# A change to a kernel

A Trainium2 kernel in Tile for eight cores. Each change is traced through the code before it is run; then its result is given, and at the end why.

## The inputs

From the reference program:

~~~python
kernel_name = 'mk_seq_preln_d1_jaxref_r4_3f6865'
~~~

The reference program's inputs, by name, type and shape, before any split over the cores:

~~~text
L0_attn_x: bfloat16 [8, 1024, 256]
L0_attn_Wq: bfloat16 [256, 256]
L0_attn_bq: bfloat16 [256]
L0_attn_Wk: bfloat16 [256, 256]
L0_attn_bk: bfloat16 [256]
L0_attn_Wv: bfloat16 [256, 256]
L0_attn_bv: bfloat16 [256]
L0_attn_Wo: bfloat16 [256, 256]
L0_attn_bo: bfloat16 [256]
L0_attn_dp_w1: bfloat16 [256, 128]
L0_attn_dp_b1: bfloat16 [128]
L0_attn_ln_g: bfloat16 [128]
L0_attn_ln_b: bfloat16 [128]
L0_attn_dp_w2: bfloat16 [128, 1]
L0_attn_dp_b2: bfloat16 [1]
L0_attn_g_w1: bfloat16 [1, 16]
L0_attn_g_b1: bfloat16 [16]
L0_attn_g_w2: bfloat16 [16, 1]
L0_attn_g_b2: bfloat16 [1]
L0_ffn_gate_w: bfloat16 [8, 256]
L0_ffn_gate_bias: bfloat16 [8]
L0_ffn_w1: bfloat16 [8, 128, 256]
L0_ffn_w2: bfloat16 [8, 256, 128]
L0_ffn_w3: bfloat16 [8, 128, 256]
L0_ffn_shared_gate_w: bfloat16 [256, 256]
L0_ffn_shared_up_w: bfloat16 [256, 256]
L0_ffn_shared_down_w: bfloat16 [256, 256]
~~~

## The kernel

This version passes the check below. Lines that stand in the diff are not repeated here, as marked.

~~~python
import concourse.bass as bass
import concourse.tile as tile
from concourse import mybir
from concourse.kernels.custom_comms.mesh import tile_mesh_allgather_device
from concourse.masks import make_identity
BF = mybir.dt.bfloat16
HF = mybir.dt.float16
F32 = mybir.dt.float32
ACTF = mybir.ActivationFunctionType
ALU = mybir.AluOpType
AX = mybir.AxisListType
S = 1024
E = 256
NB = 8
H = 16
EPS = 1e-5
# ... lines 17 to 23 stand in the diff
    a = {k[len("L0_attn_"):]: v[:] for k, v in ins.items() if k.startswith("L0_attn_")}
    f = {k[len("L0_ffn_"):]: v[:] for k, v in ins.items() if k.startswith("L0_ffn_")}
    V, G, A, T = nc.vector, nc.gpsimd, nc.scalar, nc.tensor
    with (
# ... lines 28 to 44 stand in the diff
            return t
        def bcast(eng, name, n, src):
# ... lines 47 to 140 stand in the diff
        hn = bp.tile([128, NB, 128], HF, name="hn")
# ... lines 142 to 148 stand in the diff
            V.tensor_tensor(hb, p[:, 256:384], bvh[:, 256:384], ALU.add)
            V.tensor_tensor(vtmp[:, b, :], p[:, 0:256], bvh[:, 0:256], ALU.add)
            st = wp.tile([128, 6], F32, name="sth", bufs=4)
            V.bn_stats(out=st[:], in_=hb)
            V.bn_aggr(out=mvh[:, b, :], in_=st[:])
        def gate_path():
            r = rstd_of(mvh[:, :, 1], 8, "rh")
            for b in range(NB):
                V.tensor_scalar(hn[:, b, :], hbs[:, b, :], mvh[:, b, 0:1], r[:, b:b + 1], ALU.subtract, ALU.mult)
            hg = wp.tile([128, NB, 128], HF, name="hg", bufs=1)
            V.tensor_tensor(hg[:], hn[:], lng[:, None, :].to_broadcast([128, NB, 128]), ALU.mult)
            V.tensor_tensor(hg[:], hg[:], lnb[:, None, :].to_broadcast([128, NB, 128]), ALU.add)
            hgel = wp.tile([128, NB, 128], HF, name="hgel", bufs=1)
            A.activation(hgel[:], hg[:], ACTF.Gelu)
            V.tensor_tensor(hgel[:], hgel[:], dpw2[:, None, :].to_broadcast([128, NB, 128]), ALU.mult)
            dr = wp.tile([128, NB], F32, name="dr", bufs=1)
            V.tensor_reduce(dr[:], hgel[:], AX.X, ALU.add)
            V.tensor_scalar(dr[:], dr[:], dpb2[:, 0:1], None, ALU.add)
            g1 = wp.tile([128, NB, 16], F32, name="g1", bufs=1)
            V.tensor_tensor(g1[:], dr[:, :, None].to_broadcast([128, NB, 16]), gw1[:, None, :].to_broadcast([128, NB, 16]), ALU.mult)
            V.tensor_tensor(g1[:], g1[:], gb1[:, None, :].to_broadcast([128, NB, 16]), ALU.add)
            g2 = wp.tile([128, NB, 16], F32, name="g2", bufs=1)
            A.activation(g2[:], g1[:], ACTF.Gelu)
# ... lines 172 to 378 stand in the diff
~~~

## The check

Each version is built for the chip and then run in the instruction-level simulator with its race detector on. The run must end, and the outputs must be finite and agree with the reference within bounds. A version can fail by a data race, a semaphore race, a deadlock, NaN or inf, wrong values, a read of memory that it has not written, or a refusal by the build. The simulator fills memory that was never written with NaN and refuses most reads of bytes that still belong to an earlier tile. Tile gives a tile its slot at its first write; tiles of one tag take their slots in the order in which the code first writes them, while other ready work may be reordered; a deadlock over slots is found when the kernel is built. The race detector takes semaphore waits and drains, with what follows from them, as order. Queue order serves between TensorE's matmuls and transposes, except in the row-tile case below; on another engine it does not order a compute instruction's write after an earlier compute instruction's read, whatever the distance. It also counts as data races, when nothing orders them, two engines on one PSUM bank and 32-partition quadrant, reads included; two matmuls from different row tiles of one tiling mode into one bank and quadrant; and two Pool instructions in which different Q7 cores both read or both write the same 16 partitions, the cores being counted from each operand's start partition. A wait on an engine's compute instruction covers its earlier compute instructions. Most reads of SBUF or PSUM bytes last written under another tensor's name are refused, padding included.

## Change 1, to the kernel above

~~~diff
--- before.py
+++ after.py
@@ -17,7 +17,18 @@
 SHIFT = 24.0
 GROUPS = [list(range(8))]
 def input_shard_spec():
-    return {"L0_attn_x": (("core_a", "core_b", "hbm"), None, None)}
+    w = ("core_a", "core_b", "hbm")
+    return {
+        "L0_attn_x": (w, None, None),
+        "L0_ffn_w1": (w, None, None),
+        "L0_ffn_w2": (w, None, None),
+        "L0_ffn_w3": (w, None, None),
+        "L0_ffn_shared_gate_w": (w, None),
+        "L0_ffn_shared_up_w": (w, None),
+        "L0_ffn_shared_down_w": (w, None),
+    }
+CHUNKS = [(0, 2), (2, 2), (4, 2), (6, 1), (7, 1)]
+LAG = 2
 def kernel(tc, ins, outs):
     nc = tc.nc
     out = outs[0]
@@ -28,17 +39,19 @@
         tc.sbuf_pool(name="const", bufs=1) as cp,
         tc.sbuf_pool(name="big", bufs=1) as bp,
         tc.sbuf_pool(name="work", bufs=2) as wp,
-        tc.sbuf_pool(name="pp", bufs=10) as ppool,
+        tc.sbuf_pool(name="pp", bufs=16) as ppool,
+        tc.tile_pool(name="dr", bufs=2, space=bass.MemoryType.DRAM) as drp,
         tc.psum_pool(name="ps_s", bufs=2) as ps_s,
         tc.psum_pool(name="ps_o", bufs=1) as ps_o,
-        tc.psum_pool(name="ps_m", bufs=3) as ps_m,
+        tc.psum_pool(name="ps_f", bufs=2) as ps_f,
+        tc.psum_pool(name="ps_a", bufs=1) as ps_a,
     ):
-        def misc(shape, dt=F32, name="m"):
-            return ps_m.tile(shape, dt, name=name, tag="m")
+        def pf(shape, dt=F32):
+            return ps_f.tile(shape, dt, name="pf", tag="pf")
+        def pa(shape, dt=F32):
+            return ps_a.tile(shape, dt, name="pa", tag="pa")
         x_sb = bp.tile([128, NB, E], BF, name="x_sb")
         xr = a["x"][0].rearrange("(b p) e -> p b e", p=128)
-        nc.sync.dma_start(out=x_sb[:, 0:4, :], in_=xr[:, 0:4, :])
-        nc.scalar.dma_start(out=x_sb[:, 4:8, :], in_=xr[:, 4:8, :])
         def load(eng, name, shape, src):
             t = cp.tile(shape, BF, name=name)
             eng.dma_start(out=t[:], in_=src)
@@ -47,94 +60,100 @@
             t = cp.tile([128, n], BF, name=name)
             eng.dma_start(out=t[:], in_=src.partition_broadcast(128))
             return t
+        SY, AC = nc.sync, nc.scalar
+        SY.dma_start(out=x_sb[:, 0:2, :], in_=xr[:, 0:2, :])
+        wk = load(AC, "wk", [128, 2, E], a["Wk"].rearrange("(k p) d -> p k d", p=128))
+        wq = load(SY, "wq", [128, 2, E], a["Wq"].rearrange("(k p) d -> p k d", p=128))
+        AC.dma_start(out=x_sb[:, 2:8, :], in_=xr[:, 2:8, :])
+        bk = load(SY, "bk", [128, 2], a["bk"].rearrange("(c p) -> p c", p=128))
+        bq = load(SY, "bq", [128, 2], a["bq"].rearrange("(c p) -> p c", p=128))
+        wvh = cp.tile([128, 2, 384], BF, name="wvh")
+        AC.dma_start(out=wvh[:, :, 256:384], in_=a["dp_w1"].rearrange("(k p) d -> p k d", p=128))
+        SY.dma_start(out=wvh[:, :, 0:256], in_=a["Wv"].rearrange("(k p) d -> p k d", p=128))
+        bvh = cp.tile([128, 384], BF, name="bvh")
+        SY.dma_start(out=bvh[:, 256:384], in_=a["dp_b1"].partition_broadcast(128))
+        SY.dma_start(out=bvh[:, 0:256], in_=a["bv"].partition_broadcast(128))
+        w1n = load(SY, "w1n", [128, E], f["w1"][0])
+        w3n = load(SY, "w3n", [128, E], f["w3"][0])
+        w2n = load(SY, "w2n", [128, 2, 128], f["w2"][0].rearrange("(j p) f -> p j f", p=128))
+        shn = cp.tile([96, E], BF, name="shn")
+        for i, n_ in enumerate(("shared_gate_w", "shared_up_w", "shared_down_w")):
+            SY.dma_start(out=shn[32 * i:32 * i + 32, :], in_=f[n_])
+        lng = bcast(SY, "lng", 128, a["ln_g"])
+        lnb = bcast(SY, "lnb", 128, a["ln_b"])
+        dpw2 = bcast(SY, "dpw2", 128, a["dp_w2"].rearrange("h o -> (h o)"))
+        dpb2 = bcast(SY, "dpb2", 1, a["dp_b2"])
+        gw1 = bcast(SY, "gw1", 16, a["g_w1"].rearrange("o h -> (o h)"))
+        gb1 = bcast(SY, "gb1", 16, a["g_b1"])
+        gw2 = bcast(SY, "gw2", 16, a["g_w2"].rearrange("h o -> (h o)"))
+        gb2 = bcast(SY, "gb2", 1, a["g_b2"])
+        bo = bcast(SY, "bo", E, a["bo"])
+        wo = load(SY, "wo", [128, 2, E], a["Wo"].rearrange("(k p) d -> p k d", p=128))
+        gbias = bcast(SY, "gbias", 8, f["gate_bias"])
+        gwn = load(SY, "gwn", [8, E], f["gate_w"])
+        mhalf = cp.tile([128, 8], F32, name="mhalf")
+        G.memset(mhalf[:], -0.5)
         ident = cp.tile([128, 128], BF, name="ident")
         make_identity(nc, ident[:])
         identh = cp.tile([128, 128], HF, name="identh")
-        V.tensor_copy(identh[:], ident[:])
-        wvh = cp.tile([128, 2, 384], BF, name="wvh")
-        wq = load(nc.sync, "wq", [128, 2, E], a["Wq"].rearrange("(k p) d -> p k d", p=128))
-        wk = load(nc.scalar, "wk", [128, 2, E], a["Wk"].rearrange("(k p) d -> p k d", p=128))
-        nc.sync.dma_start(out=wvh[:, :, 256:384], in_=a["dp_w1"].rearrange("(k p) d -> p k d", p=128))
-        nc.scalar.dma_start(out=wvh[:, :, 0:256], in_=a["Wv"].rearrange("(k p) d -> p k d", p=128))
-        bvh = cp.tile([128, 384], BF, name="bvh")
-        nc.sync.dma_start(out=bvh[:, 256:384], in_=a["dp_b1"].partition_broadcast(128))
-        bq = load(nc.sync, "bq", [128, 2], a["bq"].rearrange("(c p) -> p c", p=128))
-        bk = load(nc.sync, "bk", [128, 2], a["bk"].rearrange("(c p) -> p c", p=128))
-        lng = bcast(nc.sync, "lng", 128, a["ln_g"])
-        lnb = bcast(nc.sync, "lnb", 128, a["ln_b"])
-        dpw2 = bcast(nc.sync, "dpw2", 128, a["dp_w2"].rearrange("h o -> (h o)"))
-        dpb2 = bcast(nc.sync, "dpb2", 1, a["dp_b2"])
-        gw1 = bcast(nc.sync, "gw1", 16, a["g_w1"].rearrange("o h -> (o h)"))
-        gb1 = bcast(nc.sync, "gb1", 16, a["g_b1"])
-        gw2 = bcast(nc.sync, "gw2", 16, a["g_w2"].rearrange("h o -> (h o)"))
-        gb2 = bcast(nc.sync, "gb2", 1, a["g_b2"])
-        nc.sync.dma_start(out=bvh[:, 0:256], in_=a["bv"].partition_broadcast(128))
-        bo = bcast(nc.sync, "bo", E, a["bo"])
-        wo = load(nc.sync, "wo", [128, 2, E], a["Wo"].rearrange("(k p) d -> p k d", p=128))
-        gbias = bcast(nc.sync, "gbias", 8, f["gate_bias"])
-        gwn = load(nc.sync, "gwn", [8, E], f["gate_w"])
-        w1n = load(nc.gpsimd, "w1n", [128, 8, E], f["w1"].rearrange("e f d -> f e d"))
-        w3n = load(nc.gpsimd, "w3n", [128, 8, E], f["w3"].rearrange("e f d -> f e d"))
-        w2n = load(nc.gpsimd, "w2n", [128, 8, 2, 128], f["w2"].rearrange("e (j p) f -> p e j f", p=128))
-        sgn = load(nc.gpsimd, "sgn", [128, 2, E], f["shared_gate_w"].rearrange("(k p) d -> p k d", p=128))
-        sun = load(nc.gpsimd, "sun", [128, 2, E], f["shared_up_w"].rearrange("(k p) d -> p k d", p=128))
-        sdn = load(nc.gpsimd, "sdn", [128, 2, E], f["shared_down_w"].rearrange("(k p) d -> p k d", p=128))
-        hm = cp.tile([128, 8], F32, name="hm")
+        G.tensor_copy(identh[:], ident[:])
+        nshift = cp.tile([128, 1], F32, name="nshift")
+        G.memset(nshift[:], -SHIFT)
+        hm = cp.tile([128, 8, 256], HF, name="hm")
         G.memset(hm[:], 1.0)
-        G.affine_select(out=hm[:], in_=hm[:], pattern=[[-16, 8]], compare_op=ALU.is_ge, fill=0.0, base=0, channel_multiplier=1)
-        G.affine_select(out=hm[:], in_=hm[:], pattern=[[16, 8]], compare_op=ALU.is_ge, fill=0.0, base=15, channel_multiplier=-1)
-        sel = cp.tile([128, 8, 128], BF, name="sel")
-        G.memset(sel[:], 1.0)
-        G.affine_select(out=sel[:], in_=sel[:], pattern=[[-1, 8], [0, 128]], compare_op=ALU.is_equal, fill=0.0, base=0, channel_multiplier=1)
+        G.affine_select(out=hm[:], in_=hm[:], pattern=[[-16, 8], [0, 256]], compare_op=ALU.is_ge, fill=0.0, base=0, channel_multiplier=1)
+        G.affine_select(out=hm[:], in_=hm[:], pattern=[[16, 8], [0, 256]], compare_op=ALU.is_ge, fill=0.0, base=15, channel_multiplier=-1)
         low8 = cp.tile([128, 8, 8], F32, name="low8")
         up8 = cp.tile([128, 8, 8], F32, name="up8")
         for t_, sgn_ in ((low8, 1), (up8, -1)):
             G.memset(t_[:], 1.0)
             G.affine_select(out=t_[:], in_=t_[:], pattern=[[sgn_, 8], [-sgn_, 8]], compare_op=ALU.is_gt, fill=0.0, base=0, channel_multiplier=0)
-        nshift = cp.tile([128, 1], F32, name="nshift")
-        G.memset(nshift[:], -SHIFT)
-        mhalf = cp.tile([128, 8], F32, name="mhalf")
-        G.memset(mhalf[:], -0.5)
+        bqf = cp.tile([128, 2], F32, name="bqf")
+        bkf = cp.tile([128, 2], F32, name="bkf")
+        gb2f = cp.tile([128, 1], F32, name="gb2f")
         def rstd_of(var, n, name):
             r = wp.tile([128, n], F32, name=name)
             ve = wp.tile([128, n], F32, name=name + "e")
             V.tensor_scalar(ve[:], var, EPS, None, ALU.add)
             G.tensor_tensor(r[:], ve[:], mhalf[:, 0:n], ALU.pow)
             return r
-        xn = bp.tile([128, NB, E], HF, name="xn")
         xnT = bp.tile([128, 2, S], HF, name="xnT")
-        for half in range(2):
-            mv = wp.tile([128, 4, 2], F32, name="mv")
-            for b4 in range(4):
-                b = half * 4 + b4
+        kT = bp.tile([128, 2, S], HF, name="kT")
+        qm = [bp.tile([128, 8, S], HF, name=f"qm{c}") for c in range(2)]
+        def unit(u, on_act):
+            t0 = u * 256
+            mv = wp.tile([128, 2, 2], F32, name="mv")
+            for bi in range(2):
                 st = wp.tile([128, 6], F32, name="st", bufs=4)
-                V.bn_stats(out=st[:], in_=x_sb[:, b, :])
-                V.bn_aggr(out=mv[:, b4, :], in_=st[:])
-            rs = rstd_of(mv[:, :, 1], 4, "rs")
-            for b4 in range(4):
-                b = half * 4 + b4
-                V.tensor_scalar(xn[:, b, :], x_sb[:, b, :], mv[:, b4, 0:1], rs[:, b4:b4 + 1], ALU.subtract, ALU.mult)
+                V.bn_stats(out=st[:], in_=x_sb[:, 2 * u + bi, :])
+                V.bn_aggr(out=mv[:, bi, :], in_=st[:])
+            rs = rstd_of(mv[:, :, 1], 2, "rs")
+            xn = wp.tile([128, 2, E], HF, name="xn")
+            for bi in range(2):
+                V.tensor_scalar(xn[:, bi, :], x_sb[:, 2 * u + bi, :], mv[:, bi, 0:1], rs[:, bi:bi + 1], ALU.subtract, ALU.mult)
+            pt = pf([128, 2, 256], HF)
             for j in range(2):
-                pt = misc([128, 512], HF, "pt")
-                for b4 in range(4):
-                    b = half * 4 + b4
-                    T.transpose(pt[:, b4 * 128:(b4 + 1) * 128], xn[:, b, j * 128:(j + 1) * 128], identh[:])
-                A.copy(xnT[:, j, half * 512:(half + 1) * 512], pt[:])
-        kT = bp.tile([128, 2, S], HF, name="kT")
-        qT = bp.tile([128, 2, S], HF, name="qT")
-        qm = [bp.tile([128, 8, S], HF, name=f"qm{c}") for c in range(2)]
-        bqf = cp.tile([128, 2], F32, name="bqf")
-        bkf = cp.tile([128, 2], F32, name="bkf")
-        V.tensor_copy(bqf[:], bq[:])
-        V.tensor_copy(bkf[:], bk[:])
-        def proj(w, bias, dst, c, half):
-            p = misc([128, 512], F32, "pq")
-            for k in range(2):
-                T.matmul(p[:], w[:, k, c * 128:(c + 1) * 128], xnT[:, k, half * 512:(half + 1) * 512], start=(k == 0), stop=(k == 1))
-            V.tensor_scalar(dst[:, c, half * 512:(half + 1) * 512], p[:], bias[:, c:c + 1], None, ALU.add)
-        def qmask(c, lo, hi, eng):
-            for h in range(8):
-                eng.tensor_scalar(qm[c][:, h, lo:hi], qT[:, c, lo:hi], hm[:, h:h + 1], None, ALU.mult)
+                for bi in range(2):
+                    T.transpose(pt[:, j, bi * 128:(bi + 1) * 128], xn[:, bi, j * 128:(j + 1) * 128], identh[:])
+            if on_act:
+                A.copy(xnT[:, :, t0:t0 + 256], pt[:])
+            else:
+                V.tensor_copy(xnT[:, :, t0:t0 + 256], pt[:])
+            for w, bias, is_k in ((wk, bkf, True), (wq, bqf, False)):
+                p = pf([128, 2, 256], F32)
+                for c in range(2):
+                    for k in range(2):
+                        T.matmul(p[:, c, :], w[:, k, c * 128:(c + 1) * 128], xnT[:, k, t0:t0 + 256], start=(k == 0), stop=(k == 1))
+                q = None if is_k else wp.tile([128, 2, 256], HF, name="q")
+                for c in range(2):
+                    dst = kT[:, c, t0:t0 + 256] if is_k else q[:, c, :]
+                    if on_act and is_k:
+                        A.activation(dst, p[:, c, :], ACTF.Identity, bias=bias[:, c:c + 1])
+                    else:
+                        V.tensor_scalar(dst, p[:, c, :], bias[:, c:c + 1], None, ALU.add)
+                if not is_k:
+                    for c in range(2):
+                        V.tensor_tensor(qm[c][:, :, t0:t0 + 256], q[:, c, None, :].to_broadcast([128, 8, 256]), hm[:], ALU.mult)
         vp = bp.tile([128, NB, H, 17], HF, name="vp")
         gate = bp.tile([128, NB], F32, name="gate")
         vtmp = bp.tile([128, NB, 256], HF, name="vtmp")
@@ -142,7 +161,7 @@
         hbs = bp.tile([128, NB, 128], F32, name="hbs")
         mvh = bp.tile([128, NB, 2], F32, name="mvh")
         def vh_block(b):
-            p = misc([128, 384], F32, "pvh")
+            p = pf([128, 384], F32)
             for k in range(2):
                 T.matmul(p[:], xnT[:, k, b * 128:(b + 1) * 128], wvh[:, k, :], start=(k == 0), stop=(k == 1))
             hb = hbs[:, b, :]
@@ -172,207 +191,230 @@
             V.tensor_tensor(g2[:], g2[:], gw2[:, None, :].to_broadcast([128, NB, 16]), ALU.mult)
             g3 = wp.tile([128, NB], F32, name="g3", bufs=1)
             V.tensor_reduce(g3[:], g2[:], AX.X, ALU.add)
-            gb2f = wp.tile([128, 1], F32, name="gb2f", bufs=1)
-            V.tensor_copy(gb2f[:], gb2[:])
             A.activation(gate[:], g3[:], ACTF.Tanh, bias=gb2f[:])
-            G.memset(vp[:, :, :, 16:17], 1.0)
             for b in range(NB):
                 V.tensor_scalar(vp[:, b, :, 0:16], vtmp[:, b, :].rearrange("p (h d) -> p h d", d=16), gate[:, b:b + 1], None, ALU.mult)
-        w1T = bp.tile([128, 2, 8, 128], BF, name="w1T")
-        w3T = bp.tile([128, 2, 8, 128], BF, name="w3T")
-        w2T = bp.tile([128, 8, 256], BF, name="w2T")
-        sgT = bp.tile([128, 2, 256], BF, name="sgT")
-        suT = bp.tile([128, 2, 256], BF, name="suT")
-        sdT = bp.tile([128, 2, 256], BF, name="sdT")
+        wmine = bp.tile([128, 960], BF, name="wmine")
+        wall = bp.tile([128, 8, 960], BF, name="wall")
         gwT = bp.tile([128, 2, 8], BF, name="gwT")
-        def tr_group(srcs, dst, eng):
-            p = misc([128, 512], BF, "ptw")
-            for i, s_ in enumerate(srcs):
+        def weight_prep():
+            p = pa([128, 960], BF)
+            for i, s_ in enumerate([w1n[:, 0:128], w1n[:, 128:256], w3n[:, 0:128], w3n[:, 128:256], w2n[:, 0, :], w2n[:, 1, :]]):
                 T.transpose(p[:, i * 128:(i + 1) * 128], s_, ident[:])
-            if eng is A:
-                A.copy(dst, p[:])
-            else:
-                eng.tensor_copy(dst, p[:])
-        def weight_prep(eng):
-            for src, dst in ((w1n, w1T), (w3n, w3T)):
-                for j in range(2):
-                    for e0 in range(0, 8, 4):
-                        tr_group([src[:, e, j * 128:(j + 1) * 128] for e in range(e0, e0 + 4)],
-                                 dst[:, j, e0:e0 + 4, :].rearrange("p e f -> p (e f)"), eng)
-            for e0 in range(0, 8, 2):
-                tr_group([w2n[:, e, j, :] for e in (e0, e0 + 1) for j in range(2)],
-                         w2T[:, e0:e0 + 2, :].rearrange("p e d -> p (e d)"), eng)
-            for src, dst in ((sgn, sgT), (sun, suT), (sdn, sdT)):
-                tr_group([src[:, k, j * 128:(j + 1) * 128] for j in range(2) for k in range(2)],
-                         dst[:].rearrange("p j f -> p (j f)"), eng)
-            p = misc([128, 2, 8], BF, "ptg")
             for j in range(2):
-                T.transpose(p[:, j, :], gwn[:, j * 128:(j + 1) * 128], ident[0:8, 0:8])
-            V.tensor_copy(gwT[:], p[:])
-        xb = bp.tile([128, NB, E], F32, name="xb")
-        x2 = xb
+                T.transpose(p[:, 768 + j * 96:768 + (j + 1) * 96], shn[:, j * 128:(j + 1) * 128], ident[0:96, 0:96])
+            V.tensor_copy(wmine[:], p[:])
+            tile_mesh_allgather_device(tc, wall[:], wmine[:], "R p f -> S p R f", replica_groups=GROUPS)
+            p2 = pa([128, 2, 8], BF)
+            for j in range(2):
+                T.transpose(p2[:, j, :], gwn[:, j * 128:(j + 1) * 128], ident[0:8, 0:8])
+            V.tensor_copy(gwT[:], p2[:])
+        def up_w(e, which, j):
+            if e < 8:
+                o = which * 256 + j * 128
+                return wall[:, e, o:o + 128]
+            k = e - 8
+            o = 768 + j * 96 + which * 32
+            return wall[:, 4 * k:4 * k + 4, o:o + 32]
+        def down_w(e):
+            if e < 8:
+                return wall[:, e, 512:768]
+            o = 768 + (e - 8) * 96 + 64
+            return wall[:, :, o:o + 32]
+        x2 = bp.tile([128, NB, E], F32, name="x2")
         oT = bp.tile([128, 2, S], HF, name="oT")
         fin = bp.tile([128, NB, E], BF, name="fin")
-        def attn(i):
-            q0 = i * 256
+        def tiles_of(ci):
+            qb0, nqb = CHUNKS[ci]
             for c in range(2):
-                ob = ps_o.tile([128, 2, 8, 17], F32, name="ob")
-                first = [True]
-                def pv(pt, kb, heads, w, qbs):
-                    for hi, h in enumerate(heads):
-                        for qi, qb in enumerate(qbs):
-                            T.matmul(ob[:, qb, h, :], pt[:, hi, qi * 128:(qi + 1) * 128], vp[:, kb, c * 8 + h, :],
-                                     start=first[0], stop=(kb == 2 * i + qb), skip_group_check=True)
-                            first[0] = False
-                for kb in range(2 * i + 2):
-                    if kb <= 2 * i:
-                        groups, w, qbs, qs = ([0, 1, 2, 3], [4, 5, 6, 7]), 256, (0, 1), q0
-                    else:
-                        groups, w, qbs, qs = (list(range(8)),), 128, (1,), q0 + 128
-                    for hs in groups:
-                        n = len(hs)
-                        s = ps_s.tile([128, n, w], F32, name="s", tag="s")
-                        per = 512 // w
-                        for h0 in range(0, n, per):
-                            T.matmul(s[:, h0:h0 + per, :], kT[:, c, kb * 128:(kb + 1) * 128],
-                                     qm[c][:, hs[h0]:hs[h0] + per, qs:qs + w], start=True, stop=True)
-                        p = ppool.tile([128, n, w], BF, name="p", tag="p")
-                        A.activation(p[:], s[:], ACTF.Exp, bias=nshift[:], scale=0.25)
-                        if kb >= 2 * i:
-                            G.affine_select(out=p[:, :, 0:128], in_=p[:, :, 0:128], pattern=[[0, n], [1, 128]],
-                                            compare_op=ALU.is_ge, fill=0.0, base=0, channel_multiplier=-1)
-                        pv(p, kb, hs, w, qbs)
-                rc = wp.tile([128, 2, 8], F32, name="rc")
+                for kb in range(qb0 + nqb):
+                    skip = max(0, kb - qb0)
+                    w = (nqb - skip) * 128
+                    per = 1024 // w
+                    for h0 in range(0, 8, per):
+                        yield (ci, c, kb, skip, w, list(range(h0, h0 + per)))
+        def qk_exp(t):
+            ci, c, kb, skip, w, hs = t
+            qb0, nqb = CHUNKS[ci]
+            qs = (qb0 + skip) * 128
+            n = len(hs)
+            s = ps_s.tile([128, n, w], F32, name="s", tag="s")
+            per = 512 // w
+            for h0 in range(0, n, per):
+                T.matmul(s[:, h0:h0 + per, :], kT[:, c, kb * 128:(kb + 1) * 128],
+                         qm[c][:, hs[h0]:hs[h0] + per, qs:qs + w], start=True, stop=True)
+            p = ppool.tile([128, n, w], BF, name="p", tag="p")
+            A.activation(p[:], s[:], ACTF.Exp, bias=nshift[:], scale=0.25)
+            if kb >= qb0:
+                G.affine_select(out=p[:, :, 0:128], in_=p[:, :, 0:128], pattern=[[0, n], [1, 128]],
+                                compare_op=ALU.is_ge, fill=0.0, base=0, channel_multiplier=-1)
+            return p
+        obs = {}
+        def pv(t, p):
+            ci, c, kb, skip, w, hs = t
+            qb0, nqb = CHUNKS[ci]
+            first = (ci, c) not in obs
+            if first:
+                obs[(ci, c)] = ps_o.tile([128, nqb, 8, 17], F32, name="ob", tag="ob")
+            ob = obs[(ci, c)]
+            for hi, h in enumerate(hs):
+                for qi in range(nqb - skip):
+                    qb = qi + skip
+                    T.matmul(ob[:, qb, h, :], p[:, hi, qi * 128:(qi + 1) * 128], vp[:, kb, c * 8 + h, :],
+                             start=first, stop=(kb == qb0 + qb), skip_group_check=True)
+                    first = False
+            if kb == qb0 + nqb - 1 and hs[-1] == 7:
+                rc = wp.tile([128, nqb, 8], F32, name="rc")
                 V.reciprocal(rc[:], ob[:, :, :, 16])
-                on = wp.tile([128, 2, 8, 16], HF, name="on")
-                V.tensor_tensor(on[:], ob[:, :, :, 0:16], rc[:, :, :, None].to_broadcast([128, 2, 8, 16]), ALU.mult)
-                pt = misc([128, 256], HF, "pto")
-                for qb in range(2):
+                on = wp.tile([128, nqb, 8, 16], HF, name="on")
+                V.tensor_tensor(on[:], ob[:, :, :, 0:16], rc[:, :, :, None].to_broadcast([128, nqb, 8, 16]), ALU.mult)
+                pt = pa([128, nqb * 128], HF)
+                for qb in range(nqb):
                     T.transpose(pt[:, qb * 128:(qb + 1) * 128], on[:, qb].rearrange("p h d -> p (h d)"), identh[:])
-                V.tensor_copy(oT[:, c, q0:q0 + 256], pt[:])
-        def post(i):
-            q0 = i * 256
-            mv = wp.tile([128, 2, 2], F32, name="mv2")
-            for qb in range(2):
-                b = 2 * i + qb
-                p = misc([128, E], F32, "pwo")
+                V.tensor_copy(oT[:, c, qb0 * 128:(qb0 + nqb) * 128], pt[:])
+                return c == 1
+            return False
+        def post(ci):
+            qb0, nqb = CHUNKS[ci]
+            n = nqb * 128
+            mv = wp.tile([128, nqb, 2], F32, name="mv2")
+            for qb in range(nqb):
+                b = qb0 + qb
+                p = pa([128, E], F32)
                 for c in range(2):
                     T.matmul(p[:], oT[:, c, b * 128:(b + 1) * 128], wo[:, c, :], start=(c == 0), stop=(c == 1))
-                V.tensor_tensor(x2[:, b, :], p[:], xb[:, b, :], ALU.add)
+                V.tensor_tensor(x2[:, b, :], p[:], x2[:, b, :], ALU.add)
                 st = wp.tile([128, 6], F32, name="st2", bufs=4)
                 V.bn_stats(out=st[:], in_=x2[:, b, :])
                 V.bn_aggr(out=mv[:, qb, :], in_=st[:])
-            rs = rstd_of(mv[:, :, 1], 2, "rs2")
-            yn = wp.tile([128, 2, E], HF, name="yn")
-            for qb in range(2):
-                V.tensor_scalar(yn[:, qb, :], x2[:, 2 * i + qb, :], mv[:, qb, 0:1], rs[:, qb:qb + 1], ALU.subtract, ALU.mult)
-            pt = misc([128, 2, 256], HF, "pty")
+                yield
+            rs = rstd_of(mv[:, :, 1], nqb, "rs2")
+            yn = wp.tile([128, nqb, E], HF, name="yn")
+            for qb in range(nqb):
+                V.tensor_scalar(yn[:, qb, :], x2[:, qb0 + qb, :], mv[:, qb, 0:1], rs[:, qb:qb + 1], ALU.subtract, ALU.mult)
+            pt = pa([128, 2, n], HF)
             for j in range(2):
-                for qb in range(2):
+                for qb in range(nqb):
                     T.transpose(pt[:, j, qb * 128:(qb + 1) * 128], yn[:, qb, j * 128:(j + 1) * 128], identh[:])
-            yT = wp.tile([128, 2, 256], HF, name="yT")
+            yT = wp.tile([128, 2, n], HF, name="yT")
             V.tensor_copy(yT[:], pt[:])
-            pl = misc([128, 2, 8], F32, "plg")
-            for qb in range(2):
+            yield
+            pl = pa([128, nqb, 8], F32)
+            for qb in range(nqb):
                 for j in range(2):
                     T.matmul(pl[:, qb, :], yT[:, j, qb * 128:(qb + 1) * 128], gwT[:, j, :], start=(j == 0), stop=(j == 1))
-            sg = wp.tile([128, 2, 8], F32, name="sg")
+            sg = wp.tile([128, nqb, 8], F32, name="sg")
             A.activation(sg[:], pl[:], ACTF.Tanh, scale=0.5)
             V.tensor_scalar(sg[:], sg[:], 0.5, 0.5, ALU.mult, ALU.add)
-            sc = wp.tile([128, 2, 8], F32, name="sc")
-            V.tensor_tensor(sc[:], sg[:], gbias[:, None, :].to_broadcast([128, 2, 8]), ALU.add)
+            sc = wp.tile([128, nqb, 8], F32, name="sc")
+            V.tensor_tensor(sc[:], sg[:], gbias[:, None, :].to_broadcast([128, nqb, 8]), ALU.add)
             sc4 = sc[:].rearrange("p b (g k) -> p b g k", k=2)
-            gs = wp.tile([128, 2, 4], F32, name="gs")
+            gs = wp.tile([128, nqb, 4], F32, name="gs")
             V.tensor_tensor(gs[:], sc4[:, :, :, 0], sc4[:, :, :, 1], ALU.add)
-            def rank_lt2(v, n, nm):
-                d = wp.tile([128, 2, n, n], F32, name=nm + "d")
-                V.tensor_tensor(d[:], v[:, :, None, :].to_broadcast([128, 2, n, n]), v[:, :, :, None].to_broadcast([128, 2, n, n]), ALU.subtract)
-                l = wp.tile([128, 2, n, n], F32, name=nm + "l")
-                u = wp.tile([128, 2, n, n], F32, name=nm + "u")
-                for qb in range(2):
-                    V.scalar_tensor_tensor(l[:, qb], d[:, qb], 0.0, low8[:, 0:n, 0:n], ALU.is_ge, ALU.mult)
-                    V.scalar_tensor_tensor(u[:, qb], d[:, qb], 0.0, up8[:, 0:n, 0:n], ALU.is_gt, ALU.mult)
-                V.tensor_tensor(l[:], l[:], u[:], ALU.add)
-                r = wp.tile([128, 2, n], F32, name=nm + "r")
+            def rank(v, m, nm):
+                d = wp.tile([128, nqb, m, m], F32, name=nm + "d")
+                V.tensor_tensor(d[:], v[:, :, None, :].to_broadcast([128, nqb, m, m]), v[:, :, :, None].to_broadcast([128, nqb, m, m]), ALU.subtract)
+                l = wp.tile([128, nqb, m, m], F32, name=nm + "l")
+                u_ = wp.tile([128, nqb, m, m], F32, name=nm + "u")
+                for qb in range(nqb):
+                    V.scalar_tensor_tensor(l[:, qb], d[:, qb], 0.0, low8[:, 0:m, 0:m], ALU.is_ge, ALU.mult)
+                    V.scalar_tensor_tensor(u_[:, qb], d[:, qb], 0.0, up8[:, 0:m, 0:m], ALU.is_gt, ALU.mult)
+                V.tensor_tensor(l[:], l[:], u_[:], ALU.add)
+                r = wp.tile([128, nqb, m], F32, name=nm + "r")
                 V.tensor_reduce(r[:], l[:], AX.X, ALU.add)
                 return r
-            gr = rank_lt2(gs[:], 4, "gr")
-            tmp = wp.tile([128, 2, 4, 2], F32, name="tmpv")
-            V.scalar_tensor_tensor(tmp[:], gr[:, :, :, None].to_broadcast([128, 2, 4, 2]), 1.5, sc4, ALU.is_lt, ALU.mult)
-            er = rank_lt2(tmp[:].rearrange("p b g k -> p b (g k)"), 8, "er")
-            ws = wp.tile([128, 2, 8], F32, name="ws")
+            gr = rank(gs[:], 4, "gr")
+            yield
+            tmp = wp.tile([128, nqb, 4, 2], F32, name="tmpv")
+            V.scalar_tensor_tensor(tmp[:], gr[:, :, :, None].to_broadcast([128, nqb, 4, 2]), 1.5, sc4, ALU.is_lt, ALU.mult)
+            er = rank(tmp[:].rearrange("p b g k -> p b (g k)"), 8, "er")
+            yield
+            ws = wp.tile([128, nqb, 8], F32, name="ws")
             V.scalar_tensor_tensor(ws[:], er[:], 1.5, sg[:], ALU.is_lt, ALU.mult)
-            den = wp.tile([128, 2], F32, name="den")
+            den = wp.tile([128, nqb], F32, name="den")
             V.tensor_reduce(den[:], ws[:], AX.X, ALU.add)
             V.tensor_scalar(den[:], den[:], 1e-20, None, ALU.add)
             V.reciprocal(den[:], den[:])
-            ew = wp.tile([128, 2, 128], BF, name="ew")
-            G.memset(ew[:], 0.0)
-            V.scalar_tensor_tensor(ew[:, :, 0:8], ws[:], 1.25, den[:, :, None].to_broadcast([128, 2, 8]), ALU.mult, ALU.mult)
-            pe = misc([128, 256], BF, "pew")
-            for qb in range(2):
-                T.transpose(pe[:, qb * 128:(qb + 1) * 128], ew[:, qb, :], ident[:])
-            ewT = wp.tile([128, 256], BF, name="ewT")
+            ew = wp.tile([128, nqb, 8], HF, name="ew")
+            V.scalar_tensor_tensor(ew[:], ws[:], 1.25, den[:, :, None].to_broadcast([128, nqb, 8]), ALU.mult, ALU.mult)
+            pe = pa([8, n], HF)
+            for qb in range(nqb):
+                T.transpose(pe[:, qb * 128:(qb + 1) * 128], ew[:, qb, :], identh[:])
+            ewT = wp.tile([8, n], HF, name="ewT")
             V.tensor_copy(ewT[:], pe[:])
-            u = wp.tile([128, 10, 256], BF, name="u")
-            for g in range(5):
-                p1 = misc([128, 2, 256], F32, "p1")
-                p3 = misc([128, 2, 256], F32, "p3")
-                for e2 in range(2):
-                    for j in range(2):
-                        if g < 4:
-                            l1, l3 = w1T[:, j, 2 * g + e2, :], w3T[:, j, 2 * g + e2, :]
-                        else:
-                            l1, l3 = sgT[:, j, e2 * 128:(e2 + 1) * 128], suT[:, j, e2 * 128:(e2 + 1) * 128]
-                        T.matmul(p1[:, e2, :], l1, yT[:, j, :], start=(j == 0), stop=(j == 1))
-                        T.matmul(p3[:, e2, :], l3, yT[:, j, :], start=(j == 0), stop=(j == 1))
-                th = wp.tile([128, 2, 256], F32, name="th")
-                A.activation(th[:], p1[:], ACTF.Tanh, scale=0.5)
-                s1 = wp.tile([128, 2, 256], F32, name="s1")
-                V.scalar_tensor_tensor(s1[:], th[:], 1.0, p1[:], ALU.add, ALU.mult)
-                if g < 4:
-                    pb = misc([128, 2, 256], F32, "pb")
-                    for e2 in range(2):
-                        T.matmul(pb[:, e2, :], sel[:, 2 * g + e2, :], ewT[:], start=True, stop=True)
-                    s2 = wp.tile([128, 2, 256], F32, name="s2")
-                    V.tensor_tensor(s2[:], s1[:], p3[:], ALU.mult)
-                    V.tensor_tensor(u[:, 2 * g:2 * g + 2, :], s2[:], pb[:], ALU.mult)
+            ewd = drp.tile([8, n], HF, name="ewd")
+            SY.dma_start(out=ewd[:], in_=ewT[:])
+            ewb = wp.tile([128, 8, n], HF, name="ewb")
+            SY.dma_start(out=ewb[:], in_=ewd[:].rearrange("e t -> (e t)").partition_broadcast(128).rearrange("p (e t) -> p e t", e=8))
+            yield
+            g = 256 // n
+            u = wp.tile([128, 10, n], BF, name="u")
+            for e0 in [8, 9][::g] + list(range(0, 8, g)):
+                pp_ = pf([128, 2, g, n], F32)
+                for ee in range(g):
+                    for which in range(2):
+                        for j in range(2):
+                            T.matmul(pp_[:, which, ee, :], up_w(e0 + ee, which, j), yT[:, j, :], start=(j == 0), stop=(j == 1))
+                th = wp.tile([128, g, n], HF, name="th", bufs=3)
+                A.activation(th[:], pp_[:, 0], ACTF.Tanh, scale=0.5)
+                v1 = wp.tile([128, g, n], F32, name="v1", bufs=3)
+                if e0 >= 8:
+                    V.scalar_tensor_tensor(v1[:], th[:], 1.0, pp_[:, 0], ALU.add, ALU.mult)
+                    V.scalar_tensor_tensor(u[:, e0:e0 + g, :], v1[:], 0.5, pp_[:, 1], ALU.mult, ALU.mult)
                 else:
-                    V.scalar_tensor_tensor(u[:, 8:10, :], s1[:], 0.5, p3[:], ALU.mult, ALU.mult)
-            for qb in range(2):
-                b = 2 * i + qb
-                py = misc([128, E], F32, "py")
+                    z = wp.tile([128, g, n], HF, name="z", bufs=3)
+                    G.scalar_tensor_tensor(z[:], th[:], 1.0, ewb[:, e0:e0 + g, :], ALU.add, ALU.mult)
+                    V.tensor_tensor(v1[:], z[:], pp_[:, 0], ALU.mult)
+                    V.tensor_tensor(u[:, e0:e0 + g, :], v1[:], pp_[:, 1], ALU.mult)
+                yield
+            py = pf([128, nqb, E], F32)
+            for qb in range(nqb):
                 for k in range(10):
-                    r = w2T[:, k, :] if k < 8 else sdT[:, k - 8, :]
-                    T.matmul(py[:], u[:, k, qb * 128:(qb + 1) * 128], r, start=(k == 0), stop=(k == 9))
-                V.tensor_tensor(fin[:, b, :], py[:], x2[:, b, :], ALU.add)
-            every = wp.tile([128, 8, 2 * E], BF, name="every", bufs=2)
-            mine = fin[:, 2 * i:2 * i + 2, :].rearrange("p b e -> p (b e)")
+                    T.matmul(py[:, qb, :], u[:, k, qb * 128:(qb + 1) * 128], down_w(k), start=(k == 0), stop=(k == 9))
+            V.tensor_tensor(fin[:, qb0:qb0 + nqb, :], py[:], x2[:, qb0:qb0 + nqb, :], ALU.add)
+            yield
+            every = wp.tile([128, 8, nqb * E], BF, name="every", bufs=2)
+            mine = fin[:, qb0:qb0 + nqb, :].rearrange("p b e -> p (b e)")
             tile_mesh_allgather_device(tc, every[:], mine, "R p f -> S p R f", replica_groups=GROUPS)
-            for r in range(8):
-                nc.sync.dma_start(out=out[r, q0:q0 + 256, :].rearrange("(b p) e -> p b e", p=128),
-                                  in_=every[:, r, :].rearrange("p (b e) -> p b e", b=2))
-        for half in (0, 1):
-            for c in range(2):
-                proj(wk, bkf, kT, c, half)
-        for c in range(2):
-            proj(wq, bqf, qT, c, 1)
-            qmask(c, 768, 1024, V)
-        for b in range(NB):
-            vh_block(b)
-        gate_path()
-        attn(3)
-        for c in range(2):
-            qmask(c, 512, 768, G)
-            proj(wq, bqf, qT, c, 0)
-            qmask(c, 0, 512, V)
-        weight_prep(V)
-        for b in range(NB):
-            G.tensor_tensor(xb[:, b, :], x_sb[:, b, :], bo[:], ALU.add)
-        attn(2)
-        post(3)
-        attn(1)
-        post(2)
-        attn(0)
-        post(1)
-        post(0)
+            for qb in range(nqb):
+                t0 = (qb0 + qb) * 128
+                SY.dma_start(out=out[:, t0:t0 + 128, :].rearrange("r p e -> p r e"),
+                             in_=every[:, :, qb * E:(qb + 1) * E])
+            yield
+        V.tensor_copy(bkf[:], bk[:])
+        V.tensor_copy(bqf[:], bq[:])
+        unit(0, True)
+        G.memset(vp[:, :, :, 16:17], 1.0)
+        aux = []
+        pend = []
+        def pull(k):
+            while k > 0 and aux:
+                try:
+                    next(aux[0])
+                    k -= 1
+                except StopIteration:
+                    aux.pop(0)
+        def flush(limit):
+            while len(pend) > limit:
+                t, p = pend.pop(0)
+                if pv(t, p):
+                    aux.append(post(t[0]))
+        for ci in range(len(CHUNKS)):
+            for t in tiles_of(ci):
+                p = qk_exp(t)
+                pend.append((t, p))
+                if ci > 0:
+                    flush(LAG)
+                    pull(2)
+            if ci == 0:
+                for u_ in range(1, 4):
+                    unit(u_, False)
+                for b in range(NB):
+                    vh_block(b)
+                V.tensor_copy(gb2f[:], gb2[:])
+                gate_path()
+                weight_prep()
+                for b in range(NB):
+                    G.tensor_tensor(x2[:, b, :], x_sb[:, b, :], bo[:], ALU.add)
+        flush(0)
+        pull(10 ** 6)
~~~

### Trace

1. Hunks in diff order.
 - Shard spec: seven inputs now sharded over eight cores; `CHUNKS` and `LAG` are new.
 - Pools: `pp` 10 to 16 slots, a DRAM pool, `ps_m` replaced by `ps_f` (2) and `ps_a` (1).
 - Loads: reordered; `w1n`, `w3n`, `w2n` shrink, `shn` [96, 256] replaces three shared tiles, `hm` becomes [128, 8, 256] HF, `sel` goes.
 - `unit(u)` replaces LN, `proj` and `qmask`.
 - `vh_block` uses `pf`; `gb2f` and the `vp` memset move out of `gate_path`.
 - `weight_prep` gathers `wmine` into `wall`; `up_w` and `down_w` index it.
 - `tiles_of`, `qk_exp`, `pv`, and `post` as a generator; expert weights are broadcast through DRAM tile `ewd`.
 - The driver interleaves with `pend` and `aux`.

2. PSUM. `s` is [128, n, w] with n*w = 1024 fp32, 4 KiB or two banks; two slots take four. `ob` is 2*8*17*4 = 1088 bytes, one bank. `pf` peaks at [128, 2, 256] F32 = 2048 bytes, two banks. `pa` peaks at 960*2 = 1920 bytes, one bank. The sum is exactly eight. Each `s` matmul covers `per = 512 // w` heads, so 512 columns from a bank boundary. It fits.

3. SBUF. Big pool: seven 4096-byte tiles, `qm` 32768, `wall` 15360, `x2` 8192, `vp` 4352, `hn` 2048, `wmine` 1920: about 93.3 kB. Const is about 15 kB, `pp` 16*2048 = 32.8 kB, work about 62 kB (`every` 16384, `u` 10240, `ewb` 8192). The total is near 203 kB against 208 KiB, or 213 kB, with roughly 10 kB left, outside the close range.

4. Sharded shapes. `w1` [8, 128, 256] gives one expert per core, so `f["w1"][0]` is [128, 256]. `shared_gate_w` gives 32 rows, filling `shn[32*i:32*i+32]`; all 96 rows are written before the transposes. The identity `ident[0:96, 0:96]` matches K = 96.

5. Does `wall` index the right weights? Columns 0:256 hold w1 for j = 0, 1; 256:512 w3; 512:768 w2. `up_w(e, which, j)` takes `which * 256 + j * 128`: correct. For e = 9, k = 1: `wall[:, 4:8, 768 + j*96 + which*32 ...]` is f rows 128 to 255, as 4*32 = 128 columns. `down_w(9)` takes offset 768+96+64 = 928 to 960 over eight ranks: partition is f in chunk 1, columns are 8*32 = 256 outputs. The old `sdT[:, 1, :]` holds the same numbers. Rank order follows the sharding axis used for `x` and for `out[r]`. Closed on values; the operand is now a two-level free pattern, with unit inner step and matching element counts. The partition dim is still dim 0, as the Trainium skill's SBUF page requires.

6. `unit(0)` needs `x_sb[:, 0:2]`, `wk`, `wq`, `bkf`, `bqf`, all written earlier. Its `p` runs c = 0, k = 0, 1, then c = 1. The start of c = 1 clears the bank's written bits, but c = 0 is complete by then and, by the PSUM page of the Trainium skill, only bits are cleared, not data. `hm[p, h, :]` is 1 where 16h <= p <= 16h+15, matching the old mask. Units 0 to 3 cover all 1024 columns of `qm`, `kT`, `xnT`.

7. Does chunk 0 read unwritten columns? Its tiles have kb 0 and 1 and queries 0:256, so `unit(0)` suffices. It creates per c two tiles at kb 0 and one at kb 1: six `p` tiles held unflushed in 16 slots. From chunk 1 on, `flush(2)` leaves two pending after each tile. The `p` tag therefore cannot starve, and the chunk 0 `pv` calls are emitted after `gate_path` and the `vp` memset. Closed.

8. `ob` has one slot. `first` is true only for the first matmul of a (ci, c); later ones carry `start=False` onto disjoint columns whose bits that first clear left off, and they overwrite, then accumulate. Later kb accumulate per (qb, h). Completion is at kb = qb0+nqb-1 with `hs[-1] == 7`, where `rc` and `on` read it before the next `ob` is first written. For chunk 3 (6, 1): kb 0..6, w = 128, one tile per kb, skip 0, closing at kb 6. For chunk 0, kb = 1 has skip 1 and writes qb 1 only. The causal select on `p[:, :, 0:128]` falls on the diagonal block each time.

9. Could the single `pa` slot deadlock against interleaving? In `post` every `pa` tile is drained before its yield: `p` into `x2`, `pt` into `yT`, `pl` into `sg`, `pe` into `ewT`. The `pto` successor in `pv` is drained inside the call. `pf` tiles likewise: `pp_` is read by `th`, `v1`, `u` before the yield; `py` by `fin`. Only `aux[0]` runs, so two posts never hold tiles crosswise. No cycle.

10. Post arithmetic. n = 256 gives g = 1 and e0 = 8, 9, 0..7; n = 128 gives g = 2 and e0 = 8, 0, 2, 4, 6. `u` slices all ten are written before `py`. z = (tanh+1)*ew, times p1, times p3, with 1.25 in `ew`: the old product. Each V instruction has one PSUM input; `G.scalar_tensor_tensor` has SBUF operands only, as Pool must. The Trainium skill does not say more of that Pool opcode.

11. DRAM hop: `ewd` is written by a DMA from `ewT`, then read broadcast to 128 partitions. The DMA page says that one queue does not order them. Both accesses go through the pool tile `ewd`, so a dependency and a completion wait are derived. Order e, t is kept by the rearranges.

12. Output: `every[:, :, qb*E:(qb+1)*E]` is [128, 8, 256] against `out` as p r e; the five chunks cover 8 blocks once. The two `every` slots hand over after their stores. The gather helper's body is left out; its call form is the one already used, now with `wall` as well. `fin` slices are disjoint.

13. Same-bank readers on A and V (`th` and `v1` on `pp_`) go through one tensor, which is serialised by bank. The removed `sel` and `w1T` blocks have no remaining reader. `x2` is seeded on G before `post` adds into it.

14. Nothing found fails. The riskiest accesses are the strided `wall` operands and the `ewd` round trip; `o = 768 + j * 96 + which * 32` and the tile dependency on `ewd` close them. The remaining doubt is a builder refusal of a Pool op or a multi-dimensional weight operand. The forecast is a pass.

Verdict before the run: it passes the check (chance of passing: 75 in 100).

### Result

The version was refused by the build.

~~~text
AssertionError: matmul: the stationary operand (lhsT) lowers to [[7680, 128], [960, 4], [1, 32]], which must be a [K, M] pattern with exactly one free dimension (got 3 dims including the partition dim); slice or rearrange lhsT so its free dims merge (the compiler back end: "RHS AP can only have one free dimension")
~~~

## Why change 1 failed

Another version passed the same check. Against the failing version:

~~~diff
--- before.py
+++ after.py
@@ -197,6 +197,7 @@
         wmine = bp.tile([128, 960], BF, name="wmine")
         wall = bp.tile([128, 8, 960], BF, name="wall")
         gwT = bp.tile([128, 2, 8], BF, name="gwT")
+        wsh = bp.tile([128, 2, 2, 256], BF, name="wsh")
         def weight_prep():
             p = pa([128, 960], BF)
             for i, s_ in enumerate([w1n[:, 0:128], w1n[:, 128:256], w3n[:, 0:128], w3n[:, 128:256], w2n[:, 0, :], w2n[:, 1, :]]):
@@ -205,6 +206,10 @@
                 T.transpose(p[:, 768 + j * 96:768 + (j + 1) * 96], shn[:, j * 128:(j + 1) * 128], ident[0:96, 0:96])
             V.tensor_copy(wmine[:], p[:])
             tile_mesh_allgather_device(tc, wall[:], wmine[:], "R p f -> S p R f", replica_groups=GROUPS)
+            for j in range(2):
+                for i in range(2):
+                    o = 768 + j * 96 + i * 32
+                    G.tensor_copy(wsh[:, i, j, :].rearrange("p (r f) -> p r f", f=32), wall[:, :, o:o + 32])
             p2 = pa([128, 2, 8], BF)
             for j in range(2):
                 T.transpose(p2[:, j, :], gwn[:, j * 128:(j + 1) * 128], ident[0:8, 0:8])
@@ -214,8 +219,7 @@
                 o = which * 256 + j * 128
                 return wall[:, e, o:o + 128]
             k = e - 8
-            o = 768 + j * 96 + which * 32
-            return wall[:, 4 * k:4 * k + 4, o:o + 32]
+            return wsh[:, which, j, k * 128:(k + 1) * 128]
         def down_w(e):
             if e < 8:
                 return wall[:, e, 512:768]
@@ -362,10 +366,10 @@
                     V.scalar_tensor_tensor(v1[:], th[:], 1.0, pp_[:, 0], ALU.add, ALU.mult)
                     V.scalar_tensor_tensor(u[:, e0:e0 + g, :], v1[:], 0.5, pp_[:, 1], ALU.mult, ALU.mult)
                 else:
-                    z = wp.tile([128, g, n], HF, name="z", bufs=3)
-                    G.scalar_tensor_tensor(z[:], th[:], 1.0, ewb[:, e0:e0 + g, :], ALU.add, ALU.mult)
-                    V.tensor_tensor(v1[:], z[:], pp_[:, 0], ALU.mult)
-                    V.tensor_tensor(u[:, e0:e0 + g, :], v1[:], pp_[:, 1], ALU.mult)
+                    V.scalar_tensor_tensor(v1[:], th[:], 1.0, pp_[:, 0], ALU.add, ALU.mult)
+                    v2 = wp.tile([128, g, n], F32, name="v2", bufs=3)
+                    V.tensor_tensor(v2[:], v1[:], pp_[:, 1], ALU.mult)
+                    G.tensor_tensor(u[:, e0:e0 + g, :], v2[:], ewb[:, e0:e0 + g, :], ALU.mult)
                 yield
             py = pf([128, nqb, E], F32)
             for qb in range(nqb):
~~~

The message reports a matmul whose stationary operand lowers to `[[7680, 128], [960, 4], [1, 32]]`. In `up_w`, the shared branch returns `wall[:, 4 * k:4 * k + 4, o:o + 32]`. `wall` is `[128, 8, 960]`, so one partition row is 8*960 = 7680 elements. The slice takes 4 ranks, 960 elements apart, and 32 contiguous columns of each. Since 960 is not 32, the two free dims cannot merge into one of 128.

`post` passes this as the second argument of `T.matmul(pp_[:, which, ee, :], up_w(e0 + ee, which, j), yT[:, j, :], ...)`, which is the stationary operand. The rule comes from the message: lhsT must be a [K, M] pattern with exactly one free dimension. The builder asserts while the matmul is being built.

The repair adds `wsh` `[128, 2, 2, 256]`. Four `G.tensor_copy` calls gather the eight 32-column pieces per (i, j) into 256 contiguous columns, and `up_w` returns `wsh[:, which, j, k * 128:(k + 1) * 128]`, a single free dim of 128. That cures the operand with the same weights in the same order. `down_w` keeps `wall[:, :, o:o + 32]`, but as the moving operand, and the passing version still has it. The repair also moves the expert-weight product from `G.scalar_tensor_tensor` to `G.tensor_tensor`; the message does not mention that opcode.

On a chip. The build refuses this version, so no program exists and nothing reaches a chip.

The trace in hindsight. Step 5 went wrong. It worked out the slice `wall[:, 4:8, 768 + j*96 + which*32 ...]`, called it "a two-level free pattern, with unit inner step and matching element counts", and closed the legality on the partition dim alone. It assumed that the stationary side accepts any free pattern that a moving operand accepts. The strides in `wall = bp.tile([128, 8, 960], BF, name="wall")` show that 4 runs of 32 at a step of 960 do not merge, and the matmul call shows that `up_w` fills the lhsT position, while `down_w` fills the moving one. The old operands, such as `sgT[:, j, e2 * 128:(e2 + 1) * 128]`, all had one free dim.

Step 14 named "a multi-dimensional weight operand" as remaining doubt, yet claimed that the line computing `o` closes it; that line settles only the address.

Step 2 wrote "2048 bytes, two banks" for `pf`, which is right for the pool: each slot is one bank, and the two slots make two. Its total of eight stands.

To carry over. When a change slices a matmul's weights straight out of a gathered or packed buffer, write out the [step, count] pairs of the stationary operand and confirm that its free dims merge into one. Check stationary and moving operands separately.
